# A change to a kernel

A Trainium2 kernel in raw Bass. Each change is traced through the code before it is run; then its result is given, and at the end why.

## The inputs

From the reference program:

~~~python
kernel_name = 'mk_conv_seq_d4_conv_nchw512_r2_ae8121'
~~~

The reference program's inputs, by name, type and shape:

~~~text
x: float32 [8, 256, 32, 32]
L0_conv_gn_scale: float32 [256]
L0_conv_gn_bias: float32 [256]
L0_conv_qkv_w: float32 [768, 256]
L0_conv_qkv_b: float32 [768]
L0_conv_proj_w: float32 [256, 256]
L0_conv_proj_b: float32 [256]
L1_conv_Wa: float32 [192, 256]
L1_conv_Wo: float32 [256, 128]
L1_conv_gamma: float32 [1]
L2_conv_gn_weight: float32 [256]
L2_conv_gn_bias: float32 [256]
L2_conv_qkv_weight: float32 [768, 256]
L2_conv_qkv_bias: float32 [768]
L2_conv_proj_weight: float32 [256, 256]
L2_conv_proj_bias: float32 [256]
L3_conv_gamma: float32 [256]
L3_conv_beta: float32 [256]
L3_conv_w_qkv: float32 [768, 256]
L3_conv_w_out: float32 [256, 256]
L3_conv_b_out: float32 [256]
~~~

## The kernel

This version passes the check below. Parts that the changes do not touch are left out, as marked.

~~~python
from contextlib import ExitStack
import concourse.bass as bass
from concourse import mybir
F32 = mybir.dt.float32
F32R = mybir.dt.float32r
BF16 = mybir.dt.bfloat16
ALU = mybir.AluOpType
ACT = mybir.ActivationFunctionType
AX_X = mybir.AxisListType.X
P = 128
B = 8
C = 256
N = 1024
T = C // P
HEADS = 8
DH = C // HEADS
HPT = P // DH
QW = 512
NQ = N // QW
KC = N // P
QT = QW // P
HC1 = 32
VC1 = C // 2
EPS = 1e-5
SCALE = float(DH) ** -0.5
SPLIT = 3 * DH
MAXROW = SPLIT
ROWS = MAXROW + 2 * HPT
SCORE_BANKS = 2
MAX_BANKS = 3
PROB_SLOTS = 4
POOLED = 7
AFTER_FINISH = 17
LAST_PIECE = 28
ROW_SLOTS = 3
LAG = 2 * HPT
STEPS = {1: KC // HPT, 2: KC, 3: KC}
MAXIMA = {1: QT * NQ, 2: HPT * QT * NQ, 3: HPT * QT * NQ}
COLS = {name: T * i for i, name in enumerate(
    ["gn0_scale", "gn0_bias", "bv0", "proj0_b", "gn2_scale", "gn2_bias", "bq2", "bk2", "bv2", "proj2_b",
     "gn3_scale", "gn3_bias", "proj3_b", "gamma1"])}
IDENT, MEAN8, MEAN32, ZERO = 0, P, 2 * P, 3 * P
CONST_COLS = 3 * P + T
def normalise(layer):
    return ([("stats", layer, t, i) for t in range(T) for i in range(NQ)]
            + [("norm", layer), ("side", layer, "mean"), ("affine", layer)])
def split_operand(layer, m):
    return [x for i in range(NQ) for x in (("side", layer, "qk", m, i), ("stack", layer, m, i))]
def side(layer, what, n):
    return [("side", layer, what, i) for i in range(n)]
def channel_attention(first):
    if first:
        return (normalise(0) + [("side", 0, "rows")] + side(0, "turn", KC // 2))
    return ([("side", 0, "gram"), ("side", 0, "keys"), [("side", 0, "logits"), ("softmax0",)]]
            + [("side", 0, x) for x in ("attv", "attb", "projb", "mix")] + side(0, "out", T * NQ))
def before_layer1():
    return split_operand(1, 0) + side(1, "v", 2)
def after_layer1(rest=True):
    more = split_operand(2, 0) + split_operand(2, 1) + side(2, "v", KC // 2)
    return side(1, "out", T * NQ) + [("save",)] + normalise(2) + (more if rest else [])
def spread(first, last, pieces):
    return [(first + (last - first) * (2 * i + 1) // (2 * len(pieces)), x) for i, x in enumerate(pieces)]
def group_sequence():
    after = AFTER_FINISH
    end = LAST_PIECE
    late2_qk = split_operand(2, 2) + split_operand(2, 3)
    out3 = side(3, "out", T * NQ) + [("store",)]
    late2 = [(2, 0, spread(0, after, late2_qk[:4]) + spread(after, end, late2_qk[4:] + out3))]
    late2_first = [(2, 0, spread(0, end, late2_qk))]
    def layer2(prior, following):
        a = (([("load",)] if following else []) + (normalise(3) if prior else []) + [("reload",)]
             + (channel_attention(True) if following else []))
        q3 = split_operand(3, 0) + split_operand(3, 1) if prior else []
        v3 = side(3, "v", KC // 2) if prior else []
        c = channel_attention(False) if following else []
        return [(2, 1, spread(0, end, a)), (2, 2, spread(0, end, c[:3] + q3 + v3)), (2, 3, spread(0, end, c[3:]))]
    out2 = side(2, "out", T * NQ)
    layer1 = [(1, 0, []), (1, 1, [])]
    q3 = split_operand(3, 2) + split_operand(3, 3)
    early3 = [x for x in q3[:4] if x[0] == "side"]
    out1 = after_layer1(False)
    def gap(pieces):
        return (None, None, pieces)
    first = ([gap([("load",)] + channel_attention(True) + channel_attention(False) + before_layer1())] + layer1
             + [gap(after_layer1())] + late2_first)
    second = layer2(False, True) + [gap(out2 + before_layer1())] + layer1 + [gap(after_layer1())] + late2_first
    steady = (layer2(True, True)
              + [(3, 0, spread(0, 12, before_layer1()) + spread(after, end, out2),
                  [(3, 1, 12, 0, 12), (1, 0, 8, 14, 21), (1, 0, None, 22, 22), (1, 1, 8, 23, 29)]),
                 (1, 0, [], [(1, 1, None, 2, 2), (3, 1, 10, 0, 7)]),
                 (1, 1, [(1, early3[0]), (4, early3[1])], [(3, 1, 10, 0, 4), (3, 1, None, 6, 6)]),
                 (3, 1, spread(0, 12, [x for x in q3 if x not in early3]) + spread(after, end, out1[:-1]),
                  [(3, 2, 32, 15, 28), (3, 2, None, 30, 30)]),
                 (3, 2, [(0, out1[-1])]
                  + spread(3, end, split_operand(2, 0) + split_operand(2, 1) + side(2, "v", KC // 2))),
                 (3, 3, [])] + late2)
    rest3 = [(3, 1, []), (3, 2, []), (3, 3, []), gap(out3)]
    last2 = layer2(True, False) + [(3, 0, spread(0, after, q3[:4]) + spread(after, end, out2 + q3[4:]))] + rest3
    last3 = ([gap(normalise(3) + split_operand(3, 0) + split_operand(3, 1) + side(3, "v", KC // 2)),
              (3, 0, spread(0, end, q3))] + rest3)
    return [first, second, steady, last2, last3]
RUNS = [1, 1, B - 2, 1, 1]
STEADY = 2
def flat(pieces):
    return [x for piece in pieces for x in (piece if isinstance(piece, list) else [piece])]
def plans():
    out = []
    late = []
    divides = []
    def advance(plan):
        x = late.pop(0)
        plan.append(x)
        if x[0] == "values" and x[3] == STEPS[x[1]] - 1:
            plan += [("finish",) + x[1:3], ("evacuate",) + x[1:3]]
            divides.extend(("divide",) + x[1:3] + (i,) for i in range(QT))
    turns = group_sequence()
    for n, groups in enumerate(turns):
        plan = []
        sought = {}
        def seek(layer, g, count):
            first = sought.get((layer, g), 0)
            sought[layer, g] = first + count
            return [("max", layer, g, a) for a in range(first, first + count)]
        for at, (layer, g, pieces, *maxima) in enumerate(groups):
            following = groups[at + 1] if at + 1 < len(groups) else turns[n + 1][0] if n + 1 < len(turns) else (None,)
            if layer is None:
                while late:
                    advance(plan)
                plan += divides + flat(pieces)
                divides.clear()
                if following[0] is not None and at + 1 < len(groups):
                    plan += seek(*following[:2], MAXIMA[following[0]])
                    plan += [("maxrow",) + following[:2], ("rowcopy",) + following[:2]]
                continue
            slots = STEPS[layer] * HPT
            if maxima:
                maxima = maxima[0]
            elif following[0] is not None:
                maxima = [following[:2] + (MAXIMA[following[0]], 0, slots - ROW_SLOTS - 1),
                          following[:2] + (None, slots - 2, slots - 2)]
            pieces = sorted(pieces, key=lambda x: x[0])
            for slot in range(slots):
                s, j = slot // HPT, slot % HPT
                plan.append(("score", layer, g, s, j))
                late.append(("values", layer, g, s) if j == HPT - 1 else ("value", layer, g, s, j))
                for to_layer, to_g, count, low, high in maxima:
                    if count is None:
                        rowcopy_at = low if to_layer == 1 else low + 1
                        plan += [(x, to_layer, to_g) for x, y in (("maxrow", low), ("rowcopy", rowcopy_at)) if slot == y]
                    elif low <= slot <= high:
                        due = [count * (x - low) // (high - low + 1) for x in (slot, slot + 1)]
                        plan += seek(to_layer, to_g, due[1] - due[0])
                if divides and slot % 2 == 0:
                    plan.append(divides.pop(0))
                while pieces and (pieces[0][0] <= slot or slot == slots - 1):
                    plan += flat([pieces.pop(0)[1]])
                while len(late) > LAG:
                    advance(plan)
        for i, x in enumerate(plan):
            assert x[0] != "maxrow" or "side" not in [y[0] for y in plan[i:plan.index(("rowcopy",) + x[1:])]]
        out.append(plan)
    assert not late and not divides
    return out
class Events:
    def __init__(self, all_plans, events_of, weight=lambda e: 1):
        self.rank, self.events, self.weight = [], [], weight
        for plan in all_plans:
            events = [x for e in plan for x in events_of(e)]
            self.events.append(events)
            rank, n = {}, 0
            for e in events:
                n += weight(e)
                rank[e] = n
            self.rank.append(rank)
        self.total = [sum(weight(e) for e in events) for events in self.events]
        self.start = [sum(self.total[j] * RUNS[j] for j in range(i)) for i in range(len(all_plans))]
        self.ahead = 0 if self.start[STEADY] else 1
    def number(self, turn, e):
        return self.start[turn.n] + self.events[turn.n].index(e)
    def events_before(self, turn, here):
        return sum(turn.place[e] < turn.place[here] for e in self.events[turn.n])
    def slot(self, turn, e):
        assert self.total[STEADY] % PROB_SLOTS == 0
        return self.number(turn, e) % PROB_SLOTS
class Turn:
    def __init__(self, eng, all_plans, n, used=()):
        self.eng, self.n, self.plan = eng, n, all_plans[n]
        self.place = {}
        for i, e in enumerate(self.plan):
            self.place[e] = i
        self.base, self.used = {}, set()
        if n == STEADY:
            name = eng.engine.name
            self.values = [eng.alloc_register(f"awaited{i}_{name}") for i in range(2)]
            for i, events in enumerate(used):
                self.base[events] = eng.alloc_register(f"before{i}_{name}")
                eng.reg_mov(self.base[events], events.start[n] + events.ahead)
    def value(self, events, more):
        if self.n != STEADY:
            return events.start[self.n] + events.ahead + more
        self.used.add(events)
        assert events in self.base, events.events[self.n][:3]
        if more == 0:
            return self.base[events]
        self.values.reverse()
        self.eng.reg_add(self.values[0], self.base[events], more)
        return self.values[0]
    def before(self, events):
        return self.value(events, 0)
    def after(self, events, e, less=0):
        return self.value(events, events.rank[self.n][e] - less)
    def until(self, events, here):
        n = sum(events.weight(e) for e in events.events[self.n] if self.place[e] < self.place[here])
        return self.value(events, n)
    def last(self, events, any_of, here, at=None):
        ranks = [events.rank[self.n][e] for e in any_of
                 if e in events.rank[self.n] and self.place[at or e] < self.place[here]]
        if ranks:
            return self.value(events, max(ranks))
        prior = [self.n - 1] + ([self.n] if self.n == STEADY else [])
        back = [events.total[i] - events.rank[i][e] for i in prior for e in any_of
                if i >= 0 and e in events.rank[i]]
        return self.value(events, -min(back)) if back else None
    def steps_back(self, starts, start, n):
        i = starts.events[self.n].index(start) - n
        if i >= 0:
            return starts.events[self.n][i]
        prior = [self.n - 1] + ([self.n] if self.n == STEADY else [])
        found = {starts.events[k][i] for k in prior if k >= 0}
        assert len(found) <= 1
        return found.pop() if found else None
    def end(self):
        assert self.used == set(self.base), [x.events[self.n][:2] for x in set(self.base) - self.used]
        for events, register in self.base.items():
            self.eng.reg_add(register, register, events.total[self.n])
def build(nc, x, wqk0T, wv0, wp0T, rows0, waT1, woT1, wqkv2T, wp2T, wqkv3T, wp3T, cols, consts, scratch, out):
    PLANS = plans()
    def when(test, weight=lambda e: 1):
        return Events(PLANS, lambda e: [e] if test(e) else [], weight)
    LOADS_X = when(lambda e: e[0] == "load", lambda e: 16)
    SAVES = when(lambda e: e[0] == "save", lambda e: 16)
    RELOADS = when(lambda e: e[0] == "reload", lambda e: 16)
    STORES = when(lambda e: e[0] == "store", lambda e: 16)
    SIDE = when(lambda e: e[0] in ("side", "maxrow"))
    MAXES = when(lambda e: e[0] == "max")
    SCORES = when(lambda e: e[0] == "score")
    VALUES = when(lambda e: e[0] == "values")
    GROUPS = when(lambda e: e[0] == "finish")
    MAXROWS = when(lambda e: e[0] == "maxrow")
    NORMS = when(lambda e: e[0] == "norm")
    SOFTMAX0 = when(lambda e: e[0] == "softmax0")
    PIECES = when(lambda e: e[0] == "side" and e[2] == "qk")
    STEP_STARTS = when(lambda e: e[0] == "score" and e[4] == 0)
    def adds(e):
        if e[0] != "values":
            return []
        _, layer, g, s = e
        tiles = range(HPT * s, HPT * (s + 1)) if layer == 1 else [s]
        return [("add", layer, g, a) for a in tiles if a and (layer == 1 or a < POOLED)]
    ADDS = Events(PLANS, adds)
    STACKED = [Events(PLANS, lambda e, s=s: [e] if e[0] == "stack" and e[-1] % 2 == s else [],
                      lambda e: 16 * (6 if e[1] == 1 else 3)) for s in range(2)]
    OWN = {"stats": 1, "norm": 2, "softmax0": 4, "maxrow": 2, "divide": 1}
    def own_steps(e):
        if e[0] == "affine":
            return 6 if e[1] == 0 else 3
        if e[0] == "side":
            return 1 if e[2] == "mean" else 0
        return OWN.get(e[0], 0)
    VSTEPS = when(own_steps, own_steps)
    ctx = ExitStack()
    with ctx:
        def sb(name, shape, dt=F32):
            return ctx.enter_context(nc.sbuf_tensor(name, shape, dt))
        def sem(name):
            return ctx.enter_context(nc.semaphore(name))
# ... lines 277 to 294 left out
        images = {0: xa, 2: xa, 3: xb}
        normed = {0: ha, 2: ha, 3: hb}
# ... lines 297 to 306 left out
        ga = sb("ga", [P, T])
        gb = sb("gb", [P, T])
# ... lines 309 to 324 left out
        Q = sb("Q", [P, HEADS, N], F32R)
        K = sb("K", [P, HEADS, N], F32R)
# ... lines 327 to 334 left out
        psum = ctx.enter_context(nc.psum_tensor("psum", [P, 8, QW], F32))
# ... lines 336 to 352 left out
        affine_ready = sem("affine_ready")
        h_ready = sem("h_ready")
# ... lines 355 to 372 left out
        turned = sem("turned")
        block = ctx.enter_context(nc.Block())
        SEMAPHORES = [
# ... lines 376 to 381 left out
            (evacuated, GROUPS), (group_done, GROUPS)]
        def col(name, t=None):
            a = COLS[name]
            return cols_sb[:, a:a + T] if t is None else cols_sb[:, a + t:a + t + 1]
        def image(ap, b):
            return ap[b].rearrange("(t p) n -> p t n", p=P)
        LOADS = [(wqk0_sb, wqk0T), (wv0_sb, wv0), (wp_sb[0], wp0T), (wa1_sb, waT1), (wqkv_sb[2], wqkv2T),
                 (wp_sb[2], wp2T), (wqkv_sb[3], wqkv3T), (wp_sb[3], wp3T)]
        N_LOADS = len(LOADS) + 4
        def head_rows(j):
            return slice(DH * j, DH * (j + 1))
        def run(eng, program, used):
            for n in range(len(PLANS)):
                b = Turn(eng, PLANS, n, used)
                if n == STEADY:
                    with eng.Fori(n - 1, n - 1 + RUNS[n]) as number:
                        program(b, number)
                        b.end()
                else:
                    program(b, sum(RUNS[:n]) - 1)
        @block.sync
        def _(sp):
# ... lines 404 to 412 left out
            def program(b, number):
                for e in b.plan:
                    if e[0] == "load":
                        done = b.last(NORMS, [("norm", 2)], e)
                        if done is not None:
                            sp.wait_ge(h_ready, done)
                        sp.dma_start(xa[:, :, :], image(x, number + 1)).then_inc(x_loaded, 16)
                    elif e[0] == "save":
                        sp.wait_ge(side_free, b.after(SIDE, ("side", 1, "out", T * NQ - 1)))
                        sp.dma_start(image(scratch, number + 1), xa[:, :, :]).then_inc(saved, 16)
                    elif e[0] == "reload":
                        done = b.last(NORMS, [("norm", 3)], e)
                        if done is not None:
                            sp.wait_ge(h_ready, done)
                        sp.wait_ge(saved, b.last(SAVES, [("save",)], e))
                        sp.dma_start(xb[:, :, :], image(scratch, number)).then_inc(reloaded, 16)
                    elif e[0] == "stack":
                        _, layer, m, i = e
                        t, s, part = m // 2, m % 2, slice(i * QW, (i + 1) * QW)
                        low = b.after(PIECES, ("side", layer, "qk", m, i))
                        users = [(2, T * NQ - 1)] if layer == 1 else [(user, NQ * t + NQ - 1) for user in (2, 3)]
                        if layer != 1 and t == T - 1:
                            users.append((1, NQ - 1))
                        used = b.last(SCORES, [("score", user, g, STEPS[user] - 1, 3) for user, g in users], e)
                        if used is not None:
                            sp.wait_ge(score_full, used)
                        sp.wait_ge(lo_ready, low)
                        if layer == 1:
                            q, k = slice(0, HC1), slice(HC1, 2 * HC1)
                            for dst, r, src in ((Q1, 0, hi[i][q]), (Q1, 1, hi[i][q]), (Q1, 2, lo[i][q]),
                                                (K1, 0, hi[i][k]), (K1, 1, lo[i][k]), (K1, 2, hi[i][k])):
                                sp.dma_start(dst[DH * r:DH * (r + 1), part].bitcast(F32),
                                             src.bitcast(F32)).then_inc(stacked[i], 16)
                        else:
                            dst = (Q, K)[s]
                            for r, src in enumerate((hi[i], hi[i], lo[i]) if s == 0 else (hi[i], lo[i], hi[i])):
                                sp.dma_start(dst[DH * r:DH * (r + 1), HPT * t:HPT * (t + 1), part].bitcast(F32),
                                             src[:, :].bitcast(F32)).then_inc(stacked[i], 16)
                    elif e[0] == "store":
                        sp.wait_ge(side_free, b.after(SIDE, ("side", 3, "out", T * NQ - 1)))
                        sp.dma_start(image(out, number - 1), hb[:, :, :]).then_inc(stored, 16)
            run(sp, program, [NORMS, SIDE, SCORES, PIECES, SAVES])
            sp.wait_ge(stored, STORES.ahead + 16 * B)
        @block.gpsimd
        def _(pool):
            pool.memset(K[MAXROW:ROWS, :, :].bitcast(F32), 0.0).then_inc(kones, 1)
            for j in range(HPT):
                for t in range(T):
                    pool.wait_ge(kones, 1 + 2 * (T * j + t))
                    pool.memset(K[MAXROW:MAXROW + 2 * j + 2, HPT * t + j, :].bitcast(F32), 1.0).then_inc(kones, 1)
                    pool.wait_ge(kones, 2 + 2 * (T * j + t))
                    pool.memset(K[MAXROW:MAXROW + max(2 * j, 1), HPT * t + j, :].bitcast(F32),
                                0.0 if j else 1.0).then_inc(kones, 1)
            pool.wait_ge(set_up, 4)
            def program(b, number):
                for e in b.plan:
                    if e[0] == "affine":
                        pool.wait_ge(var_ready, b.after(NORMS, ("norm", e[1])))
                        pool.tensor_tensor(rstd[:, :], gvar[:, :], half_power[:, :], ALU.pow).then_inc(rstd_ready, 1)
                    elif e[0] == "values":
                        _, layer, g, s = e
                        slot, before = prob[VALUES.slot(b, e)], prob[VALUES.slot(b, e) - 1]
                        for add in adds(e):
                            a = add[3]
                            j = a % HPT if layer == 1 else HPT - 1
                            pool.wait_ge(exp_done, b.last(SCORES, [("score", layer, g, s, j)], e))
                            if layer == 1:
                                total, this, first = acc[:, 0, :], slot[:, j, :], slot[:, 0, :]
                            else:
                                total, this, first = acc[:, :, :], slot[:, :, :], before[:, :, :]
                            if a == 1:
                                pool.wait_ge(values_done, b.until(GROUPS, e))
                            else:
                                pool.wait_ge(added, b.after(ADDS, add, 1))
                            pool.tensor_tensor(total, first if a == 1 else total, this, ALU.add).then_inc(added, 1)
            run(pool, program, [NORMS, SCORES, GROUPS, ADDS])
        @block.scalar
        def _(act):
            act.wait_ge(loaded, 16 * N_LOADS)
            act.activation(ident_bf[:, :], const_sb[:, IDENT:IDENT + P], ACT.Identity).then_inc(set_up, 1)
            def program(b, number):
                for e in b.plan:
                    if e[0] == "affine":
                        layer = e[1]
                        if layer == 0:
                            read = b.last(SIDE, [("side", 2, "v", KC // 2 - 1)], e)
                            if read is not None:
                                act.wait_ge(side_free, read)
                        elif layer == 3:
                            left = b.last(STORES, [("store",)], e)
                            if left is not None:
                                act.wait_ge(stored, left)
                        act.wait_ge(affine_ready, b.after(NORMS, ("norm", layer)))
                        for t in range(T):
                            ins = act.activation(normed[layer][:, t, :], images[layer][:, t, :], ACT.Identity,
                                                 bias=gb[:, t:t + 1], scale=ga[:, t:t + 1])
                        ins.then_inc(h_ready, 1)
                    elif e[0] == "side":
                        layer, what = e[1], e[2]
                        if layer == 0 and what in ("rows", "turn", "gram", "keys", "attv", "mix"):
                            act.wait_ge(side_full, b.after(SIDE, e))
                            if what == "rows":
                                act.copy(su_rows[:, :], side_bank[0:1, :]).then_inc(side_free, 1)
                            elif what == "turn":
                                i = e[3]
                                act.copy(hT[:, 2 * i:2 * i + 2, :].rearrange("p a c -> p (a c)"),
                                         side_bank).then_inc(side_free, 1)
                            else:
                                dst = {"gram": gram, "keys": gk, "attv": attv, "mix": mixT}[what]
                                act.copy(dst[:, :, :].rearrange("p t c -> p (t c)"), side_bank).then_inc(side_free, 1)
                        elif what == "qk":
                            m, i = e[3], e[4]
                            act.wait_ge(stacked[i], b.until(STACKED[i], e))
                            act.wait_ge(side_full, b.after(SIDE, e))
                            if layer == 1:
                                act.activation(hi[i][0:2 * HC1, :], side_bank[0:2 * HC1, :],
                                               ACT.Identity).then_inc(hi_ready, 1)
                            else:
                                bias = col(("bq2", "bk2")[m % 2], m // 2) if layer == 2 else const_sb[:, ZERO:ZERO + 1]
                                act.activation(hi[i][:, :], side_bank, ACT.Identity, bias=bias).then_inc(hi_ready, 1)
                        elif what == "v":
                            act.wait_ge(side_full, b.after(SIDE, e))
                            i, per = e[3], KC // 2 if layer == 1 else 2
                            act.copy(vT[layer][:, per * i:per * (i + 1), :],
                                     side_bank.rearrange("p (a c) -> p a c", a=per)).then_inc(side_free, 1)
                    elif e[0] == "softmax0":
                        act.wait_ge(l0_ready, b.after(SOFTMAX0, e))
                        act.activation(l0[:, :, :], l0[:, :, :], ACT.Exp, scale=SCALE).then_inc(l0_exp, 1)
                    elif e[0] in ("maxrow", "rowcopy"):
                        _, layer, g = e
                        if e[0] == "maxrow":
                            act.wait_ge(side_full, b.after(SIDE, e))
                        if layer == 1:
                            if e[0] == "rowcopy":
                                act.copy(Q1[MAXROW:MAXROW + 2, g * QW:(g + 1) * QW],
                                         side_bank[MAXROW:MAXROW + 2, :]).then_inc(side_free, 1)
                        else:
                            t, qc, half = g // NQ, g % NQ, HPT // 2
                            head = HPT * t + (half if e[0] == "rowcopy" else 0)
                            ins = act.copy(Q[MAXROW:ROWS, head:head + half, qc * QW:(qc + 1) * QW],
                                           side_bank[MAXROW:ROWS, :].unsqueeze(1).broadcast_to([2 * HPT, half, QW]))
                            if e[0] == "rowcopy":
                                ins.then_inc(side_free, 1)
                    elif e[0] == "evacuate":
                        _, layer, g = e
                        act.wait_ge(values_done, b.after(GROUPS, ("finish", layer, g)))
                        dst = att1 if layer == 1 else att[:, g // NQ, :]
                        act.copy(dst[:, (g % NQ) * QW:(g % NQ + 1) * QW], values_bank).then_inc(evacuated, 1)
                    elif e[0] == "score":
                        _, layer, g, s, j = e
                        start = ("score", layer, g, s, 0)
                        if j == 0:
                            lead = STEP_STARTS.start[b.n] - VALUES.start[b.n]
                            used = lead + STEP_STARTS.events[b.n].index(start) + 1 - PROB_SLOTS
                            if VALUES.start[b.n] + used > 0:
                                act.wait_ge(prob_used, b.value(VALUES, used))
                            old = b.steps_back(STEP_STARTS, start, PROB_SLOTS)
                            if old is not None:
                                _, old_layer, old_g, old_s, _ = old
                                a = HPT * old_s + HPT - 1 if old_layer == 1 else max(1, old_s)
                                if old_layer == 1 or old_s < POOLED:
                                    at = ("values", old_layer, old_g, old_s if old_layer == 1 else a)
                                    act.wait_ge(added, b.last(ADDS, [("add", old_layer, old_g, a)], e, at))
                        act.wait_ge(score_full, b.after(SCORES, e))
                        act.activation(prob[STEP_STARTS.slot(b, start)][:, j, :],
                                       score_bank[(SCORES.rank[b.n][e] - 1) % SCORE_BANKS], ACT.Exp,
                                       scale=1.0 if layer == 1 else SCALE).then_inc(exp_done, 1)
            run(act, program, [GROUPS, NORMS, STORES, SIDE, STACKED[0], STACKED[1], SOFTMAX0, SCORES, VALUES, ADDS])
        @block.vector
        def _(dve):
# ... lines 583 to 588 left out
            def program(b, number):
                for e in b.plan:
                    steps = [0]
                    def own(ins):
                        steps[0] += 1
                        ins.then_inc(vstep, 1)
                        dve.wait_ge(vstep, b.after(VSTEPS, e, own_steps(e) - steps[0]))
                    if e[0] == "stats":
                        _, layer, t, i = e
                        if layer == 0 and (t, i) == (0, 0):
                            dve.wait_ge(x_loaded, b.after(LOADS_X, ("load",)))
                        dve.bn_stats(stats[:, t, i, :], images[layer][:, t, i * QW:(i + 1) * QW]).then_inc(vstep, 1)
                        steps[0] += 1
                    elif e[0] == "norm":
                        layer = e[1]
                        dve.wait_ge(vstep, b.after(VSTEPS, ("stats", layer, T - 1, NQ - 1)))
                        dve.sem_inc(turned, 1)
                        for t in range(T):
                            ins = dve.bn_aggr(mv[:, t, :], stats[:, t, :, :].rearrange("p a s -> p (a s)"))
                        own(ins)
                        own(dve.tensor_tensor(small[:, :], mv[:, :, 0], mv[:, :, 0], ALU.mult))
                        dve.tensor_tensor(mv[:, :, 1], mv[:, :, 1], small[:, :], ALU.add).then_inc(moments_ready, 1)
                    elif e[0] == "affine":
                        layer = e[1]
                        dve.wait_ge(rstd_ready, b.after(NORMS, ("norm", layer)))
                        applied = b.last(NORMS, [("norm", x) for x in images if x != layer], e)
                        if applied is not None:
                            dve.wait_ge(h_ready, applied)
                        own(dve.tensor_tensor(ga[:, :], rstd[:, :], col(f"gn{layer}_scale"), ALU.mult))
                        own(dve.tensor_tensor(small[:, :], gm[:, :, 0], ga[:, :], ALU.mult))
                        own(dve.tensor_tensor(gb[:, :], col(f"gn{layer}_bias"), small[:, :], ALU.subtract))
                        if layer == 0:
                            own(dve.tensor_tensor(small[:, :], mv[:, :, 0], ga[:, :], ALU.mult))
                            own(dve.tensor_tensor(small[:, :], small[:, :], gb[:, :], ALU.add))
                            own(dve.tensor_scalar(hsum[:, :], small[:, :], float(N), None, ALU.mult))
                        dve.sem_inc(affine_ready, 1)
                    elif e[0] == "softmax0":
                        dve.wait_ge(side_full, b.after(SIDE, ("side", 0, "logits")))
                        logits = side_bank[:, 0:T * DH].rearrange("p (t d) -> p t d", t=T)
                        own(dve.tensor_reduce(l0max[:, :], logits, AX_X, ALU.max))
                        dve.tensor_tensor(l0[:, :, :], logits, l0max[:, :].unsqueeze(2).broadcast_to([P, T, DH]),
                                          ALU.subtract).then_inc(l0_ready, 1)
                        dve.wait_ge(l0_ready, b.after(SOFTMAX0, e))
                        dve.sem_inc(side_free, 1)
                        dve.wait_ge(l0_exp, b.after(SOFTMAX0, e))
                        own(dve.tensor_reduce(l0sum[:, :], l0[:, :, :], AX_X, ALU.add))
                        own(dve.reciprocal(l0sum[:, :], l0sum[:, :]))
                        own(dve.tensor_tensor(l0[:, :, :], l0[:, :, :],
                                              l0sum[:, :].unsqueeze(2).broadcast_to([P, T, DH]), ALU.mult))
                        dve.transpose(l0T[:, :, :].rearrange("p t d -> p (t d)"),
                                      l0[:, :, :].rearrange("p t d -> p (t d)")).then_inc(l0T_ready, 1)
                    elif e[0] == "side":
                        layer, what = e[1], e[2]
                        if what == "mean":
                            dve.wait_ge(side_full, b.after(SIDE, e))
                            dve.tensor_copy(gm[:, :, :].rearrange("p t s -> p (t s)"),
# ... lines 645 to 656 left out
                        elif what == "qk":
# ... lines 658 to 662 left out
                            else:
                                bias = col(("bq2", "bk2")[m % 2], m // 2) if layer == 2 else 0.0
                                dve.scalar_tensor_tensor(lo[i][:, :], side_bank, bias, hi[i][:, :].bitcast(F32),
                                                         ALU.add, ALU.subtract).then_inc(lo_ready, 1)
                            dve.wait_ge(lo_ready, b.after(PIECES, e))
                            dve.sem_inc(side_free, 1)
                        elif what == "out":
                            i = e[3]
                            t, part = i // NQ, slice((i % NQ) * QW, (i % NQ + 1) * QW)
                            if layer == 2 and i == 0:
                                dve.wait_ge(reloaded, b.after(RELOADS, ("reload",)))
                            dve.wait_ge(side_full, b.after(SIDE, e))
                            if layer == 0:
# ... lines 676 to 689 left out
                    elif e[0] == "max":
                        _, layer, g, a = e
                        dve.wait_ge(max_full, b.after(MAXES, e))
                        bank = max_bank[(MAXES.rank[b.n][e] - 1) % MAX_BANKS]
                        dve.tensor_reduce(maxpart[layer][:, a // NQ, a % NQ:a % NQ + 1], bank, AX_X,
                                          ALU.max).then_inc(max_free, 1)
                    elif e[0] == "maxrow":
                        _, layer, g = e
                        n = MAXIMA[layer] // NQ
                        dve.wait_ge(max_free, b.after(MAXES, ("max", layer, g, MAXIMA[layer] - 1)))
                        own(dve.tensor_reduce(negmax[:, 0:n], maxpart[layer][:, 0:n, :], AX_X, ALU.max, negate=True))
                        rows = b.last(SIDE, [x for plan in PLANS for x in plan if x[0] == "maxrow"], e)
                        if rows is not None:
                            dve.wait_ge(side_free, rows)
                        own(dve.tensor_copy(maxsplit[:, 0:n, 0], negmax[:, 0:n]))
                        dve.tensor_tensor(maxsplit[:, 0:n, 1], negmax[:, 0:n], maxsplit[:, 0:n, 0],
                                          ALU.subtract).then_inc(maxsplit_ready, 1)
                    elif e[0] == "divide":
# ... lines 708 to 710 left out
                        if i == 0:
                            dve.wait_ge(evacuated, b.last(GROUPS, [("finish", layer, g)], e))
                        own(dve.reciprocal(rsum[:, part], sums_bank[:, part]))
                        ins = dve.tensor_tensor(dst[:, part], dst[:, part], rsum[:, part], ALU.mult)
# ... lines 715 to 719 left out
        def _(pe):
# ... lines 721 to 730 left out
            def program(b, number):
                for e in b.plan:
                    if e[0] in ("side", "maxrow"):
                        pe.wait_ge(side_free, b.after(SIDE, e, 1))
                    if e[0] == "side":
                        layer, what = e[1], e[2]
                        if what == "mean":
                            pe.wait_ge(moments_ready, b.after(NORMS, ("norm", layer)))
                            mean = MEAN8 if layer == 0 else MEAN32
                            ins = pe.matmul(side_bank[:, 0:2 * T], const_sb[:, mean:mean + P],
                                            mv[:, :, :].rearrange("p t s -> p (t s)"), start=True, stop=True)
                        elif what == "rows":
                            pe.wait_ge(h_ready, b.after(NORMS, ("norm", 0)))
                            for t in range(T):
                                pe.matmul(side_bank[0:1, t * P:(t + 1) * P], hsum[:, t:t + 1], ident,
# ... lines 746 to 806 left out
                        elif what == "qk":
# ... lines 808 to 813 left out
                            else:
                                if m == 0 and i == 0:
                                    pe.wait_ge(h_ready, b.after(NORMS, ("norm", layer)))
                                o = (m % 2) * C + (m // 2) * P
                                for t in range(T):
# ... lines 819 to 829 left out
                        elif what == "out":
                            i = e[3]
                            ot, part = i // NQ, slice((i % NQ) * QW, (i % NQ + 1) * QW)
                            if layer != 0 and i == 0:
                                g = NQ - 1 if layer == 1 else T * NQ - 1
                                pe.wait_ge(group_done, b.last(GROUPS, [("finish", layer, g)], e))
                            if layer == 1:
                                ins = pe.matmul(side_bank, wo1_sb[:, ot * P:(ot + 1) * P], att1[:, part],
# ... lines 838 to 844 left out
                    elif e[0] == "max":
# ... lines 846 to 850 left out
                        if a == 0 and (layer == 1 and g == 0 or layer != 1 and g % NQ == 0):
                            ms = [0] if layer == 1 else [g // NQ * 2, g // NQ * 2 + 1]
                            for i in range(2):
                                pe.wait_ge(stacked[i], b.last(STACKED[i], [("stack", layer, m, i) for m in ms], e))
                        if layer == 1:
                            q = (g * QT + a // NQ) * P
                            left, right = Q1[0:SPLIT, q:q + P], K1[0:SPLIT, half]
                        else:
# ... lines 859 to 861 left out
                            left, right = Q[0:SPLIT, HPT * t + j, q:q + P], K[0:SPLIT, HPT * t + j, half]
                        pe.matmul(max_bank[(r - 1) % MAX_BANKS], left, right, start=True, stop=True).then_inc(max_full, 1)
                    elif e[0] == "maxrow":
                        _, layer, g = e
# ... lines 866 to 872 left out
                    elif e[0] == "score":
# ... lines 874 to 879 left out
                        if s == 0 and j == 0:
                            pe.wait_ge(side_free, b.last(SIDE, [("maxrow", layer, g)], e))
                        if layer == 1:
                            kt = HPT * s + j
# ... lines 884 to 888 left out
                        pe.matmul(score_bank[(r - 1) % SCORE_BANKS], left, right,
                                  start=True, stop=True).then_inc(score_full, 1)
                    elif e[0] in ("value", "values"):
                        layer, g, s = e[1:4]
                        j = e[4] if e[0] == "value" else HPT - 1
                        slot = prob[VALUES.slot(b, ("values", layer, g, s))]
                        if s == 0 and j == 0 and GROUPS.start[b.n] + GROUPS.events_before(b, e):
                            pe.wait_ge(evacuated, b.until(GROUPS, e))
                        pe.wait_ge(exp_done, b.last(SCORES, [("score", layer, g, s, j)], e))
                        if layer == 1:
                            kt = HPT * s + j
# ... lines 900 to 914 left out
                    elif e[0] == "finish":
                        _, layer, g = e
                        add = ("add", layer, g, (KC if layer == 1 else POOLED) - 1)
                        at = ("values", layer, g, STEPS[1] - 1 if layer == 1 else POOLED - 1)
                        pe.wait_ge(added, b.last(ADDS, [add], e, at))
                        if (layer == 1 or POOLED == KC) and GROUPS.start[b.n] + GROUPS.events_before(b, e):
                            pe.wait_ge(group_done, b.until(GROUPS, e))
# ... lines 922 to 929 left out
def kernel(**inputs):
# ... lines 931 to 934 left out
    def column(v):
        return v.reshape(T, P).T
    def beside(v):
        return v.reshape(T, HPT, DH, -1).transpose(0, 2, 1, 3).reshape(v.shape)
    def qkv(w):
        return np.concatenate([beside(w[:C]), beside(w[C:2 * C]), w[2 * C:]]).T
# ... lines 941 to 960 left out
    args = {k: nc.dram_tensor(f"in_{k}", v.shape, F32, kind="ExternalInput").ap() for k, v in arrays.items()}
    scratch = nc.dram_tensor("scratch", (B, C, N), F32, kind="Internal").ap()
    out = nc.dram_tensor("out_0", (B, C, N), F32, kind="ExternalOutput").ap()
# ... lines 964 to 967 left out
~~~

## The check

Each version is built for the chip and then run in the instruction-level simulator with its race detector on. The run must end, and the outputs must be finite and agree with the reference within bounds. A version can fail by a data race, a semaphore race, a deadlock, NaN or inf, wrong values, a read of memory that it has not written, or a refusal by the build. The simulator fills memory that was never written with NaN and refuses most reads of bytes that still belong to an earlier tile. The race detector takes semaphore waits and drains, with what follows from them, as order. Queue order serves between TensorE's matmuls and transposes, except in the row-tile case below; on another engine it does not order a compute instruction's write after an earlier compute instruction's read, whatever the distance. It also counts as data races, when nothing orders them, two engines on one PSUM bank and 32-partition quadrant, reads included; two matmuls from different row tiles of one tiling mode into one bank and quadrant; and two Pool instructions in which different Q7 cores both read or both write the same 16 partitions, the cores being counted from each operand's start partition. A wait on an engine's compute instruction covers its earlier compute instructions. Most reads of SBUF or PSUM bytes last written under another tensor's name are refused, padding included.

## Change 1, to the kernel above

~~~diff
--- before.py
+++ after.py
@@ -43,7 +43,8 @@
 CONST_COLS = 3 * P + T
 def normalise(layer):
     return ([("stats", layer, t, i) for t in range(T) for i in range(NQ)]
-            + [("norm", layer), ("side", layer, "mean"), ("affine", layer)])
+            + [("norm", layer), ("side", layer, "mean"), ("power", layer), ("affine", layer)]
+            + [("apply", layer, t) for t in range(T)])
 def split_operand(layer, m):
     return [x for i in range(NQ) for x in (("side", layer, "qk", m, i), ("stack", layer, m, i))]
 def side(layer, what, n):
@@ -68,12 +69,17 @@
     late2 = [(2, 0, spread(0, after, late2_qk[:4]) + spread(after, end, late2_qk[4:] + out3))]
     late2_first = [(2, 0, spread(0, end, late2_qk))]
     def layer2(prior, following):
-        a = (([("load",)] if following else []) + (normalise(3) if prior else []) + [("reload",)]
-             + (channel_attention(True) if following else []))
+        a = [(0, ("load",))] if following else []
+        if prior:
+            a += zip((1, 2, 3, 4, 5, 7, 8, 13, 14, 15), normalise(3))
+        a.append((16, ("reload",)))
+        if following:
+            a += zip((8, 9, 10, 11, 12, 16, 17, 22, 23, 24), normalise(0))
+        turned = ([("side", 0, "rows")] + side(0, "turn", KC // 2)) if following else []
         q3 = split_operand(3, 0) + split_operand(3, 1) if prior else []
         v3 = side(3, "v", KC // 2) if prior else []
         c = channel_attention(False) if following else []
-        return [(2, 1, spread(0, end, a)), (2, 2, spread(0, end, c[:3] + q3 + v3)), (2, 3, spread(0, end, c[3:]))]
+        return [(2, 1, a), (2, 2, spread(0, end, turned + c[:3] + q3)), (2, 3, spread(0, end, c[3:] + v3))]
     out2 = side(2, "out", T * NQ)
     layer1 = [(1, 0, []), (1, 1, [])]
     q3 = split_operand(3, 2) + split_operand(3, 3)
@@ -89,10 +95,11 @@
                   [(3, 1, 12, 0, 12), (1, 0, 8, 14, 21), (1, 0, None, 22, 22), (1, 1, 8, 23, 29)]),
                  (1, 0, [], [(1, 1, None, 2, 2), (3, 1, 10, 0, 7)]),
                  (1, 1, [(1, early3[0]), (4, early3[1])], [(3, 1, 10, 0, 4), (3, 1, None, 6, 6)]),
-                 (3, 1, spread(0, 12, [x for x in q3 if x not in early3]) + spread(after, end, out1[:-1]),
-                  [(3, 2, 32, 15, 28), (3, 2, None, 30, 30)]),
-                 (3, 2, [(0, out1[-1])]
-                  + spread(3, end, split_operand(2, 0) + split_operand(2, 1) + side(2, "v", KC // 2))),
+                 (3, 1, spread(0, 12, [x for x in q3 if x not in early3])
+                  + [*zip((17, 18, 19, 20, 20, 21, 22, 23, 24, 25, 27, 28), out1)],
+                  [(3, 2, 32, 14, 27), (3, 2, None, 29, 29)]),
+                 (3, 2, [*zip((3, 5, 6), out1[-3:])]
+                  + spread(8, end, split_operand(2, 0) + split_operand(2, 1) + side(2, "v", KC // 2))),
                  (3, 3, [])] + late2)
     rest3 = [(3, 1, []), (3, 2, []), (3, 3, []), gap(out3)]
     last2 = layer2(True, False) + [(3, 0, spread(0, after, q3[:4]) + spread(after, end, out2 + q3[4:]))] + rest3
@@ -136,8 +143,8 @@
             if maxima:
                 maxima = maxima[0]
             elif following[0] is not None:
-                maxima = [following[:2] + (MAXIMA[following[0]], 0, slots - ROW_SLOTS - 1),
-                          following[:2] + (None, slots - 2, slots - 2)]
+                maxima = [following[:2] + (MAXIMA[following[0]], 0, slots - ROW_SLOTS - 2),
+                          following[:2] + (None, slots - ROW_SLOTS, slots - ROW_SLOTS)]
             pieces = sorted(pieces, key=lambda x: x[0])
             for slot in range(slots):
                 s, j = slot // HPT, slot % HPT
@@ -466,7 +473,7 @@
             pool.wait_ge(set_up, 4)
             def program(b, number):
                 for e in b.plan:
-                    if e[0] == "affine":
+                    if e[0] == "power":
                         pool.wait_ge(var_ready, b.after(NORMS, ("norm", e[1])))
                         pool.tensor_tensor(rstd[:, :], gvar[:, :], half_power[:, :], ALU.pow).then_inc(rstd_ready, 1)
                     elif e[0] == "values":
@@ -492,21 +499,22 @@
             act.activation(ident_bf[:, :], const_sb[:, IDENT:IDENT + P], ACT.Identity).then_inc(set_up, 1)
             def program(b, number):
                 for e in b.plan:
-                    if e[0] == "affine":
-                        layer = e[1]
-                        if layer == 0:
+                    if e[0] == "apply":
+                        _, layer, t = e
+                        if layer == 0 and t == 0:
                             read = b.last(SIDE, [("side", 2, "v", KC // 2 - 1)], e)
                             if read is not None:
                                 act.wait_ge(side_free, read)
-                        elif layer == 3:
+                        elif layer == 3 and t == 0:
                             left = b.last(STORES, [("store",)], e)
                             if left is not None:
                                 act.wait_ge(stored, left)
-                        act.wait_ge(affine_ready, b.after(NORMS, ("norm", layer)))
-                        for t in range(T):
-                            ins = act.activation(normed[layer][:, t, :], images[layer][:, t, :], ACT.Identity,
-                                                 bias=gb[:, t:t + 1], scale=ga[:, t:t + 1])
-                        ins.then_inc(h_ready, 1)
+                        if t == 0:
+                            act.wait_ge(affine_ready, b.after(NORMS, ("norm", layer)))
+                        ins = act.activation(normed[layer][:, t, :], images[layer][:, t, :], ACT.Identity,
+                                             bias=gb[:, t:t + 1], scale=ga[:, t:t + 1])
+                        if t == T - 1:
+                            ins.then_inc(h_ready, 1)
                     elif e[0] == "side":
                         layer, what = e[1], e[2]
                         if layer == 0 and what in ("rows", "turn", "gram", "keys", "attv", "mix"):
~~~

### Trace

1. The diff, in order.
- `normalise`: gains `("power", layer)` and two `("apply", layer, t)` entries, so it goes from 7 to 10 events.
- `layer2`: fixed slots for load, `normalise(3)`, reload and `normalise(0)`; "rows" and "turn" move to group (2,2), `v3` to (2,3). Touches stats, mv, small, gm, gvar, rstd, ga, gb, h_ready, affine_ready.
- steady (3,1)/(3,2): `out1` is split 12 and 3; the maxima of (3,2) move one slot earlier.
- default maxima: the last max slot becomes slots-5, and maxrow goes to slots-3.
- Pool: pow is issued at "power" instead of "affine".
- ACT: normalisation is issued one `t` per "apply", with the waits at t = 0 and the increment at t = T-1.

2. Lengths. `normalise` gives 4 stats, norm, mean, power, affine, 2 apply = 10, and both zips in `layer2` hold 10 slots. `out1` is 4 outs, save and 10 = 15. Its zip holds 12 slots, ending with power at 28, and `out1[-3:]` is affine, apply 0, apply 1 at 3, 5, 6. Nothing is dropped or doubled.

3. Does the assertion about a "side" between maxrow and rowcopy fire at build? In (3,1) maxrow is at 29 and rowcopy at 30, and the last side is mean at 27. Default groups of 32 slots have maxrow at 29 and rowcopy at 30, while `spread(0, 28, ...)` ends at 27 or before. Layer 1 groups have 8 slots: maxes 0..3, two each, then maxrow and rowcopy both at 5, with no pieces in the default ones. The assertion holds.

4. Are the operands of (3,2)'s maxima stacked before slot 14? The remaining pieces of `q3` go to `spread(0, 12, ...)`, the last at 11. PE's wait `b.last(STACKED[i], [("stack", layer, m, i) for m in ms], e)` finds them before it in the plan. This closes.

5. Steady's group (2,1) by slot, sorted stably:
- 0 load; 1-4 stats(3); 5 norm(3); 7 mean(3)
- 8 power(3), stats(0,0,0); 9-11 stats(0)
- 12 norm(0)
- 13 affine(3); 14, 15 apply(3)
- 16 reload, mean(0); 17 power(0); 22 affine(0); 23, 24 apply(0)

Before the change all of `normalise(3)` came ahead of `normalise(0)`. Now norm(0) lies between norm(3) and affine(3).

6. Do the shared buffers survive that overlap? For stats: norm(3)'s `bn_aggr` is passed through `own`, which waits on vstep, before stats(0) writes at 8. For mv: norm(0) rewrites it at 12, after PE's mean(3) matmul read it; DVE's "side mean" at 7 waits `side_full`, so that read is finished. affine(3) reads gm, not mv, since the mv lines stand under `if layer == 0`. For gm: mean(0) rewrites it at 16, after affine(3) at 13. For gvar: DVE's `rstd_ready` wait in affine(3) covers the Pool read before mean(0). Part of the mean branch is left out, but its printed position is enough. The buffers close.

7. Are the waits keyed to NORMS still right under the overlap? NORMS ranks "norm" events in plan order. The first turn has norm(0) and norm(2), and the second has norm(0) and norm(2), so steady starts at 4. In steady norm(3) has rank 1, norm(0) rank 2, norm(2) rank 3. `ahead` is 0 because `start[STEADY]` is nonzero.

8. Pool at power(3) waits var_ready for rank 1, value 5, and increments rstd_ready to 5. DVE at affine(3) waits `rstd_ready, b.after(NORMS, ("norm", layer))`, also 5. That is met.

9. Next on DVE: `applied = b.last(NORMS, [("norm", x) for x in images if x != layer], e)`. `images` has keys 0, 2 and 3, so for layer 3 the candidates are norm(0) and norm(2). `last` keeps those with `self.place[at or e] < self.place[here]`. norm(0) at slot 12 is placed before affine(3) at slot 13 and is kept; norm(2), in group (3,1), is not. `max(ranks)` is 2, so the wait is `h_ready >= 4 + 2 = 6` in the first trip.

10. What can bring h_ready to 6? Its increment is now in ACT's apply at `t == T - 1`, one per normalisation. Four have occurred before steady. The fifth is apply(3, 1), and the sixth is apply(0, 1) at slot 24. Apply(3, 0) waits `affine_ready, b.after(NORMS, ("norm", layer))` = 5. The fifth `dve.sem_inc(affine_ready, 1)` stands at the end of DVE's affine(3) branch, behind the wait of step 9.

11. So DVE sits in affine(3) waiting for h_ready 6, while ACT sits in apply(3, 0) waiting for affine_ready 5, with h_ready at 4. The sixth increment also needs affine(0), further down DVE's own stream. Could another engine raise h_ready? The printed increment is ACT's alone, and every other use printed is a wait. An initial offset does not help, since `ahead` is 0. In the old plan norm(0) followed affine(3), and `last` fell back to the previous norm(2), value 4 in the first trip.

12. Does an earlier turn fail first? The first turn runs whole normalisations with no other between. The second uses `layer2(False, True)`, where only `normalise(0)` is present: affine(0) finds no other norm before it in its turn and takes norm(2) of the turn before, value 2, already applied. affine(2) finds norm(0), rank 1, value 3, whose apply precedes it. Both pass.

13. ACT's split apply elsewhere: both t write disjoint columns of `normed`, and the increment on the later ACT instruction covers the earlier by the check's rule. ga and gb for affine(0) would be protected by norm(3), rank 1. The Pool pow keeps its operands. No earlier fault shows.

14. Forecast: the first turns run, then steady's first trip stops with DVE and ACT each waiting on the other, on every schedule, since both waits are fixed by plan position. The deadlock is the fault met first.

Verdict before the run: it deadlocks (chance of passing: 3 in 100).

### Result

The version deadlocked.

~~~text
DeadlockException: Deadlock detected!
simulate(): machine quiescent with 10 timeline(s) still parked — deadlock:
  Core 0: DVE waits for ACT, ACT waits for DVE.
  The program has branches, so an instruction said to be still to come may never run.
  Core 0: DVE is stuck at I-5205 (TensorTensor, kernel.py:625): h_ready (Sem113) is 4 and must be >= 6. ACT I-1931 (Activation, kernel.py:514) would add 1, but comes 3 instructions after I-1927, where ACT is stuck; 4 more instructions would add to it.
  Core 0: ACT is stuck at I-1927 (Activation, kernel.py:514): affine_ready (Sem112) is 4 and must be >= 5. DVE I-5214 (EventSemaphore, just before kernel.py:702) would add 1, but comes 6 instructions after I-5205, where DVE is stuck; 4 more instructions would add to it.
  Core 0: SP is stuck at I-200 (EventSemaphore, just before kernel.py:435): h_ready (Sem113) is 4 and must be >= 5. ACT I-1931 (Activation, kernel.py:514) would add 1, but comes 3 instructions after I-1927, where ACT is stuck; 4 more instructions would add to it.
  Core 0: PL is stuck at I-683 (TensorTensor, kernel.py:478): var_ready (Sem
~~~

## Trying a fix

Steps 8 to 11 found this fault. DVE at I-5205 (line 625, `affine` of layer 3) wants h_ready 6 with 4 there; ACT at I-1927 (line 514, first `apply`) wants affine_ready 5 with 4 there. The repair drops the unapplied norm(0) from layer 3's candidates, leaving norm(2).

~~~diff
--- before.py
+++ after.py
@@ -620,5 +620,5 @@
                         layer = e[1]
                         dve.wait_ge(rstd_ready, b.after(NORMS, ("norm", layer)))
-                        applied = b.last(NORMS, [("norm", x) for x in images if x != layer], e)
+                        applied = b.last(NORMS, [("norm", x) for x in images if x != layer and (layer, x) != (3, 0)], e)
                         if applied is not None:
                             dve.wait_ge(h_ready, applied)
~~~

In steady, affine(3) falls back to norm(2) of the turn before, so it waits for h_ready 4 on the first trip, which is met and still protects `ga` and `gb`. Affine(0) still waits for apply(3), and affine(2) for apply(0). `small` is covered by the first `own` wait. The risk is a race that the deadlock hid, in left-out lines such as the rest of the mean branch or the users of `turned`; the printed buffers close, so a pass is likely. Chance of passing: 84 in 100.

The patched version passed the check.

The pass confirms that affine(3) can run before apply(0) and that no race lay hidden behind the deadlock; the patched version was not run on a chip. The patch cures the fault and gives up no overlap. The literal pair `(3, 0)` ties it to this plan, though: another interleaving could need its own exclusion. In the last turn `last` finds neither norm(0) nor norm(2), so affine(3) has no `h_ready` wait there, as before the patch.

## Why change 1 failed

The rule, which comes from the code and the message: a wait that guards `ga` and `gb` has to count only normalisations whose apply does not depend on the waiting branch. `last` goes by the place of "norm", not of "affine" or "apply". In the passing kernel norm(3), its mean and affine(3) all preceded `normalise(0)`, so `last` fell back to the preceding turn's norm(2), already applied. A chip would hang too: the Trainium skill's "Debugging Trainium Hangs" lists unsatisfiable semaphore waits as a cause of hangs (not run).

The trace in hindsight. The forecast was right. Steps 9 to 11 decided it, and they hold. Step 6 leaned partly on the left-out mean branch for `gm` and `gvar`, which it admitted. The result also shows that the earlier turns got past their `h_ready` waits, since both counters stood at 4. The doubts about shared `stats`, `mv` and `gm` were settled not by the stopped run but by the patched version, where the simulator ran the same interleaving through. Step 13's point that norm(3) protects `ga` and `gb` for affine(0) holds there: the patch leaves that lookup as it was.

To carry over. When a change interleaves two sequences that used to run whole, recompute every wait that looks up "the latest earlier event" by plan position, and check that the increment it now waits for does not depend on the waiting instruction itself.
